# A change to a kernel

A Trainium2 kernel in raw Bass. Each change is traced through the code before it is run; then its result is given, and at the end why.

## The inputs

The reference program's inputs, by name, type and shape:

~~~text
L0_attn_x: float32 [2, 1024, 512]
L0_attn_Wu: float32 [512, 512]
L0_attn_bu: float32 [512]
L0_attn_Wv: float32 [512, 512]
L0_attn_bv: float32 [512]
L0_attn_Wg1: float32 [128, 512]
L0_attn_bg1: float32 [128]
L0_attn_Wg2: float32 [512, 128]
L0_attn_bg2: float32 [512]
L0_attn_conv_w: float32 [512, 1, 3]
L0_attn_conv_b: float32 [512]
L0_ffn_gate_weight: float32 [8, 512]
L0_ffn_wi: float32 [8, 512, 2048]
L0_ffn_wo: float32 [8, 2048, 512]
~~~

## The kernel

This version passes the check below. Parts that the changes do not touch are left out, as marked.

~~~python
from contextlib import ExitStack
import concourse.bass as bass
from concourse import mybir
ALU = mybir.AluOpType
ACT = mybir.ActivationFunctionType
F32 = mybir.dt.float32
F32R = mybir.dt.float32r
BF16 = mybir.dt.bfloat16
I32 = mybir.dt.int32
AX_X = mybir.AxisListType.X
P = 128
BATCH, SEQ, D = 2, 1024, 512
T = BATCH * SEQ
TILES = T // P
DC = D // P
E, INTER = 8, 2048
CAP = 320
SLOTS = E * CAP
PARTS = [(0, 128), (128, 128), (256, 64)]
WIDTHS = (208, *range(224, CAP, 16), CAP)
GROUP = 4
GROUPS = TILES // GROUP
GT = GROUP * P
UNIT = 512
UNITS = INTER // UNIT
HALF = 256
STEPS = INTER // HALF
ICS = HALF // P
DH = D // 4
ROW = D + 4
W_COL, STD_COL, MEAN_COL, TOKEN_COL = range(D, ROW)
EPS = 1e-5
KB = 1024
GATE0, BU0, BV0, BG20, CB0, BG10, CW0, SMALL = 0, 32, 36, 40, 44, 48, 49, 64
def build_kernel(nc, x, wuT, wvT, wg1T, wg2T, small_in, wi, wo, out):
    x_tiles = x.rearrange("b (n p) d -> p (b n) d", p=P)
    out_tiles = out[0:T, :].rearrange("(n p) d -> p n d", p=P)
    disp = nc.dram_tensor("disp", [SLOTS + T, ROW], F32, kind="Internal").ap()
    x1 = nc.dram_tensor("x1", [T + SLOTS, D], F32, kind="Internal").ap()
    with ExitStack() as ctx:
        base = (nc.sbuf_base + 31) // 32 * 32
        top = [base]
        def at(name, shape, dt, offset):
            return nc.alloc_sbuf_tensor_at(name, shape, dt, offset=offset)
        def size(shape, dt):
            n = 2 if dt is BF16 else 4
            for s in shape[1:]:
                n *= s
            return (n + 31) // 32 * 32
        def put(name, shape, dt):
            t = at(name, shape, dt, top[0])
            top[0] += size(shape, dt)
            return t
        a_xt = top[0]
        xt = put("xt", [P, TILES, D], F32)
        a_xn = top[0]
        xn = put("xn", [P, TILES, ROW], F32)
        wu = [put(f"wu{k}", [P, DC, D], F32R) for k in "hl"]
        wv = [put(f"wv{k}", [P, DC, D], F32R) for k in "hl"]
        wg1 = [put(f"wg1{k}", [P, DC, DH], F32R) for k in "hl"]
        wg2 = [put(f"wg2{k}", [P, D], F32R) for k in "hl"]
        ident = put("ident", [P, P], F32)
# ... lines 63 to 67 left out
        small = put("small", [P, SMALL], F32)
# ... lines 69 to 82 left out
        shared = top[0]
# ... lines 84 to 97 left out
        ffn_top = top[0]
        top[0] = a_gel
        zeros = put("zeros", [P, SLOTS // P // 4 * TOKEN_COL], F32)
        xTt = put("xTt", [P, 2, DC, GT], F32)
        lgT = put("lgT", [E, GT], F32)
        each = [P, E, GROUP]
        lg = put("lg", each, F32)
# ... lines 105 to 107 left out
        t4 = put("t4", [P, 2, 9, GROUP], F32)
        before = put("before", [P, GROUPS + 1, E], BF16)
        so_far = put("so_far", [P, E], F32)
        assert top[0] <= ffn_top
        xr = at("xr", [P, len(PARTS), D], F32, a_xn)
        eotok = at("eotok", [P, len(PARTS), D], F32, a_xn + size(xr.shape, F32))
        raw_u = [at(f"raw_u{k}", [P, DC, D], F32, a_xt + 8 * KB * k) for k in range(2)]
        raw_g1 = at("raw_g1", [P, DC, DH], F32, a_xt + 16 * KB)
        raw_g2 = at("raw_g2", [P, D], F32, a_xt + 18 * KB)
        top[0] = shared
        xT = put("xT", [P, DC, SEQ + 2], F32)
        xTh = put("xTh", [P, 2, DC, GT], F32R)
        xTl = put("xTl", [P, 2, DC, GT], F32R)
        glh = put("glh", [P, 2, DC, GT], F32R)
        gll = put("gll", [P, 2, DC, GT], F32R)
        hh = put("hh", [P, GT], F32R)
        hl = put("hl", [P, GT], F32R)
        gate = put("gate", [P, GT], F32)
        ug = put("ug", [P, GT], F32)
        vg = [put(f"vg{k}", [P, GT], F32) for k in range(2)]
        convT = put("convT", [P, DC, GT], F32)
        assert max(top[0], ffn_top) <= nc.sbuf_usable_end, (top[0], ffn_top, nc.sbuf_usable_end)
        acc = [ctx.enter_context(nc.psum_tensor(f"acc{k}", [P, 512], F32)) for k in range(4)]
        psH = [ctx.enter_context(nc.psum_tensor(f"psH{k}", [P, 512], F32)) for k in range(2)]
        psT = [ctx.enter_context(nc.psum_tensor(f"psT{k}", [P, 512], F32)) for k in range(2)]
# ... lines 133 to 135 left out
        def sem(name):
            return ctx.enter_context(nc.semaphore(name))
# ... lines 138 to 186 left out
        layers = [Layer(0), Layer(1)]
        x_tile = [sem(f"x_tile{j}") for j in range(GROUP)]
        x_in = [sem(f"x_in{g}") for g in range(1, GROUPS)]
        small_loaded = sem("small_loaded")
# ... lines 191 to 203 left out
        n_rstd = sem("n_rstd")
        n_xn = sem("n_xn")
# ... lines 206 to 209 left out
        n_xTl = sem("n_xTl")
        p_ring = sem("p_ring")
        a_h = sem("a_h")
        d_hh = sem("d_hh")
        d_hl = sem("d_hl")
        a_gate = sem("a_gate")
        d_ug = sem("d_ug")
        d_vg = sem("d_vg")
        d_glob = sem("d_glob")
# ... lines 219 to 222 left out
        d_conv = sem("d_conv")
        p_conv = sem("p_conv")
        d_addc = sem("d_addc")
        p_uv = sem("p_uv")
        d_addu = sem("d_addu")
        block = ctx.enter_context(nc.Block())
        HELD = [(0, psT[0]), (2, psH[1]), (1, psT[1])]
        RING = 1 + 3 * DC
        @block.sync
        def _(sp):
            sp.dma_start(small[:, :], small_in).then_inc(small_loaded, 16)
            for j in range(GROUP):
                sp.dma_start(xt[:, j, :], x_tiles[:, j, :]).then_inc(x_tile[j], 16)
            for g in range(1, GROUPS):
                sp.dma_start(xt[:, g * GROUP:(g + 1) * GROUP, :],
# ... lines 238 to 405 left out
        def _(act):
            copy = ACT.Copy
            for n, s in enumerate(layers):
                act.sem_inc(s.gelu_done, ICS)
                act.sem_inc(s.eoT_done, 1)
                def norm(g, rstd_sem, xn_sem, tiles=GROUP):
                    act.wait_ge(rstd_sem, 2 * (g + 1))
                    for t in range(g * GROUP, g * GROUP + tiles):
                        ins = act.activation(xn[:, t, 0:D], xt[:, t, :], ACT.Identity,
                                             bias=shift[:, t:t + 1], scale=rstd[:, t:t + 1])
                    ins.then_inc(xn_sem, 1)
                def copy_tokens(g, s=s):
                    for c in range(DC):
                        act.wait_ge(s.xT_done, DC * g + c + 1)
                        if c == 0 and g >= 2:
                            act.wait_ge(s.logits_done, g - 1)
                        act.activation(xTt[:, g % 2, c, :], psT[c % 2][:, :], copy).then_inc(s.xT_copied, 1)
                def exps(g, s=s):
                    act.wait_ge(s.diff_done, g + 1)
# ... lines 425 to 427 left out
                for g in range(GROUPS):
                    if n == 1 and g >= 2:
                        norm(g, s.rstd_done, s.xn_done)
                    copy_tokens(g)
                    if n == 0 and g + 1 < GROUPS:
                        norm(g + 1, s.rstd_done, s.xn_done)
                    if g >= 2:
# ... lines 435 to 504 left out
                def place(g):
                    return 1 + (g % 2) * GT
                def copy_xT(g):
                    if g == 2:
                        act.wait_ge(d_tap, 2 * DC)
                    if g == 3:
                        act.wait_ge(d_conv, 2 * DC)
                    for c in range(DC):
                        act.wait_ge(n_T, DC * g + c + 1)
                        act.activation(xT[:, c, place(g):place(g) + GT], psT[c % 2][:, :], copy).then_inc(n_xT, 1)
                def split_xT(g):
                    act.wait_ge(n_xT, DC * (g + 1))
                    if g >= 2:
                        act.wait_ge(p_ring, RING * (g - 1))
                    for c in range(DC):
                        act.activation(xTh[:, g % 2, c, :], xT[:, c, place(g):place(g) + GT],
                                       copy).then_inc(n_xTh, 1)
                def conv_mid(g):
                    if g >= 1:
                        act.wait_ge(p_conv, GROUP * g)
                    for c in range(DC):
                        act.activation(convT[:, c, :], xT[:, c, place(g):place(g) + GT], ACT.Identity,
                                       bias=small[:, CB0 + c:CB0 + c + 1],
                                       scale=small[:, CW0 + 3 * c + 1:CW0 + 3 * c + 2]).then_inc(a_conv, 1)
                def relu(g):
                    act.wait_ge(p_ring, RING * g + 1)
                    if g >= 1:
                        act.wait_ge(d_glob, DC * g)
                    act.activation(ug[:, :], acc[(RING * g) % 4][:, :], ACT.Relu,
                                   bias=small[:, BG10:BG10 + 1]).then_inc(a_h, 1)
                def glob_hi(i):
                    g, c = divmod(i, DC)
                    act.wait_ge(d_glob, i + 1)
                    if g >= 2:
                        act.wait_ge(p_uv, GROUP * (g - 1))
                    act.activation(glh[:, g % 2, c, :], vg[c % 2][:, :], copy).then_inc(a_glh, 1)
                norm(0, n_rstd, n_xn, GROUP // 2)
                copy_xT(0)
                split_xT(0)
                relu(0)
                for g in range(GROUPS):
                    for c in range(DC):
                        i = DC * g + c
                        u = RING * g + 1 + 3 * c
                        if c == 3 and g + 1 < GROUPS:
                            copy_xT(g + 1)
                        act.wait_ge(p_ring, u + 1)
                        if i >= 1:
                            act.wait_ge(d_vg, i)
                        act.activation(gate[:, :], acc[u % 4][:, :], ACT.Sigmoid,
                                       bias=small[:, BG20 + c:BG20 + c + 1]).then_inc(a_gate, 1)
                        if c >= 1:
                            glob_hi(i - 1)
                        if c == 1:
                            conv_mid(g)
                        if c == 2 and g + 1 < GROUPS:
                            norm(g + 1, n_rstd, n_xn)
                    if g + 1 < GROUPS:
                        split_xT(g + 1)
                        relu(g + 1)
                    glob_hi(DC * g + DC - 1)
                    if g >= 2:
                        norm(g - 2, nxt.rstd_done, nxt.xn_done)
        @block.vector
        def _(dve):
            seq = [0]
            def then(ins):
                ins.then_inc(dve_seq, 1)
                seq[0] += 1
            def settle():
                dve.wait_ge(dve_seq, seq[0])
            def lo(out, full, hi):
                return dve.tensor_tensor(out, full, hi.bitcast(F32), ALU.subtract)
            def moments(g, var_sem, loaded):
                q = slice(g * GROUP, (g + 1) * GROUP)
                for j in range(GROUP):
                    if loaded and (j == 0 or loaded[j] is not loaded[j - 1]):
                        dve.wait_ge(loaded[j], 16)
                    then(dve.bn_stats(stats[:, j, :], xt[:, g * GROUP + j, :]))
                settle()
                for j in range(GROUP):
                    then(dve.bn_aggr(mv[:, g * GROUP + j, :], stats[:, j, :]))
                settle()
                then(dve.tensor_scalar(neg_mean[:, q], mv[:, q, 0], -1.0, None, ALU.mult))
                settle()
                dve.tensor_scalar(var[:, q], mv[:, q, 1], EPS, None, ALU.add).then_inc(var_sem, 1)
            def norm_half(rstd_sem, xn0_sem):
                dve.wait_ge(rstd_sem, 1)
                for t in range(GROUP // 2, GROUP):
                    ins = dve.tensor_scalar(xn[:, t, 0:D], xt[:, t, :], mv[:, t, 0:1], rstd[:, t:t + 1],
                                            ALU.subtract, ALU.mult)
                ins.then_inc(xn0_sem, 1)
            by_t = "p e t -> p t e"
            def over(a, k):
                return t4[:, a, k:k + 1, :].to_broadcast(each)
# ... lines 600 to 625 left out
            def rows(g, s):
                a = g % 2
                q = slice(g * GROUP, (g + 1) * GROUP)
                dve.wait_ge(s.rank_done, g + 1)
                dve.tensor_tensor(r8[:, a], ps_rank[a].rearrange("p (e t) -> p e t", e=E), ohb[:, a],
                                  ALU.mult).then_inc(s.rank_used, 1)
                dve.wait_ge(s.exp_done, g + 1)
                then(dve.tensor_reduce(t4[:, a, 2, :], sel[:, a].rearrange(by_t), AX_X, ALU.add))
                dve.wait_ge(s.rank_used, g + 1)
                then(dve.tensor_reduce(t4[:, a, 4, :], r8[:, a].rearrange(by_t), AX_X, ALU.add))
                settle()
                then(dve.reciprocal(t4[:, a, 3, :], t4[:, a, 2, :]))
                then(dve.tensor_scalar(t4[:, a, 6, :], t4[:, a, 4, :], float(CAP), None, ALU.is_le))
                then(dve.tensor_tensor(t4[:, a, 7, :], t4[:, a, 4, :], t4[:, a, 5, :], ALU.add))
                settle()
                then(dve.tensor_tensor(t4[:, a, 8, :], t4[:, a, 7, :], spare[:, q], ALU.subtract))
                then(dve.scalar_tensor_tensor(xn[:, q, W_COL], t4[:, a, 3, :], 0.5, t4[:, a, 6, :],
                                              ALU.mult, ALU.mult))
                settle()
                then(dve.tensor_tensor(t4[:, a, 8, :], t4[:, a, 8, :], t4[:, a, 6, :], ALU.mult))
                settle()
                dve.tensor_tensor(to_row[:, q], t4[:, a, 8, :], spare[:, q], ALU.add).then_inc(s.rows_done, 1)
            def all_taken(s):
                dve.wait_ge(s.rank_done, GROUPS + 1)
                dve.tensor_copy(taken[:, :], ps_logit[0][:, 0:E]).then_inc(s.taken_done, 1)
            def start_count(s):
                then(dve.memset(so_far[:, :], 0.0))
                dve.memset(before[:, 0, :], 0.0).then_inc(s.before_done, 1)
            dve.memset(zeros[:, :], 0.0).then_inc(dve_const, 1)
            then(dve.memset(one_col[:, :], 1.0))
            for n, s in enumerate(layers):
                dve.sem_inc(s.ht_lo, 2)
                dve.sem_inc(s.out_dve, 3)
                start_count(s)
                if n == 0:
                    moments(0, s.var_done, x_tile)
                    norm_half(s.rstd_done, s.xn_done0)
                    for g in range(1, GROUPS):
                        moments(g, s.var_done, [x_in[g - 1]] * GROUP)
                    dve.wait_ge(pool_const, 10)
                for g in range(GROUPS):
                    choose(g, s)
                    if g >= 1:
                        rows(g - 1, s)
                rows(GROUPS - 1, s)
# ... lines 671 to 738 left out
                nxt = layers[1]
                def place(g):
                    return 1 + (g % 2) * GT
                def xT_lo(g):
                    for c in range(DC):
                        dve.wait_ge(n_xTh, DC * g + c + 1)
                        if c == 0 and g >= 2:
                            dve.wait_ge(p_ring, RING * (g - 1))
                        lo(xTl[:, g % 2, c, :], xT[:, c, place(g):place(g) + GT],
                           xTh[:, g % 2, c, :]).then_inc(n_xTl, 1)
                def split_h(g):
                    dve.wait_ge(a_h, g + 1)
                    dve.tensor_copy(hh[:, :], ug[:, :]).then_inc(d_hh, 1)
                    dve.wait_ge(d_hh, g + 1)
                    lo(hl[:, :], ug[:, :], hh[:, :]).then_inc(d_hl, 1)
                def glob_lo(i):
                    g, c = divmod(i, DC)
                    dve.wait_ge(a_glh, i + 1)
                    lo(gll[:, g % 2, c, :], vg[c % 2][:, :], glh[:, g % 2, c, :]).then_inc(d_gll, 1)
                def chain(g, c):
                    i = DC * g + c
                    u = RING * g + 1 + 3 * c
                    dve.wait_ge(a_gate, i + 1)
                    dve.wait_ge(p_ring, u + 2)
                    if c == 0:
                        dve.wait_ge(d_hl, g + 1)
                    else:
                        dve.wait_ge(d_glob, i)
                    dve.scalar_tensor_tensor(ug[:, :], acc[(u + 1) % 4][:, :], small[:, BU0 + c:BU0 + c + 1],
                                             gate[:, :], ALU.add, ALU.mult).then_inc(d_ug, 1)
                    if i >= 1:
                        glob_lo(i - 1)
                    dve.wait_ge(d_ug, i + 1)
                    start = 0.0 if g % 2 == 0 else carry[:, c:c + 1]
                    then(dve.tensor_tensor_scan(ug[:, :], one_col[:, :].to_broadcast([P, GT]), ug[:, :],
                                                start, ALU.mult, ALU.add))
                    dve.wait_ge(p_ring, u + 3)
                    dve.scalar_tensor_tensor(vg[c % 2][:, :], acc[(u + 2) % 4][:, :],
                                             small[:, BV0 + c:BV0 + c + 1],
                                             gate[:, :], ALU.add, ALU.mult).then_inc(d_vg, 1)
                    settle()
                    dve.wait_ge(d_vg, i + 1)
                    if g % 2 == 0:
                        then(dve.tensor_copy(carry[:, c:c + 1], ug[:, GT - 1:GT]))
                    dve.tensor_tensor(vg[c % 2][:, :], vg[c % 2][:, :], ug[:, :], ALU.mult).then_inc(d_glob, 1)
                def tap(g, k):
                    q = place(g) + k - 1
                    if k == 0:
                        dve.wait_ge(n_pad, 2)
                    else:
                        dve.wait_ge(n_xT, DC * (g + 2 - g % 2))
                    for c in range(DC):
                        dve.wait_ge(d_tap if k else a_conv, DC * g + c + 1)
                        dve.scalar_tensor_tensor(
                            convT[:, c, :], xT[:, c, q:q + GT],
                            small[:, CW0 + 3 * c + k:CW0 + 3 * c + k + 1], convT[:, c, :],
                            ALU.mult, ALU.add).then_inc(d_conv if k else d_tap, 1)
                def add_conv(g):
                    for w in range(GROUP * g, GROUP * (g + 1)):
                        dve.wait_ge(p_conv, w + 1)
                        dve.tensor_tensor(xt[:, w, :], psT[w % 2][:, :], xt[:, w, :], ALU.add).then_inc(d_addc, 1)
                def add_uv(w):
                    dve.wait_ge(p_uv, w + 1)
                    dve.wait_ge(d_addc, w + 1)
                    dve.tensor_tensor(xt[:, w, :], psH[w % 2][:, :], xt[:, w, :], ALU.add).then_inc(d_addu, 1)
                def next_moments(g):
                    dve.wait_ge(d_addu, GROUP * (g + 1))
                    moments(g, nxt.var_done, None)
                moments(0, n_var, x1_tile)
# ... lines 808 to 810 left out
                for g in range(GROUPS):
                    more = g + 1 < GROUPS
                    for c in range(DC):
                        chain(g, c)
                        if c == 0:
                            if g >= 2:
                                add_uv(GROUP * (g - 2) + 3)
                            if g >= 1:
                                add_conv(g - 1)
                        elif g >= 1:
                            add_uv(GROUP * (g - 1) + c - 1)
                        if c == 1 and more:
                            moments(g + 1, n_var, [x1_in[g]] * GROUP)
                        if c == 2:
                            tap(g, 0)
                            if g >= 2:
                                next_moments(g - 2)
                        if c == 3:
                            if more:
                                xT_lo(g + 1)
                                split_h(g + 1)
                            tap(g, 2)
                glob_lo(DC * GROUPS - 1)
                add_uv(GROUP * (GROUPS - 2) + 3)
                next_moments(GROUPS - 2)
                add_conv(GROUPS - 1)
                for j in range(GROUP):
                    add_uv(GROUP * (GROUPS - 1) + j)
                next_moments(GROUPS - 1)
        @block.tensor
        def _(pe):
            def product(out, lhs, rhs, first, last):
                (lh, ll), (rh, rl) = lhs, rhs
                pe.matmul(out, lh, rh, start=first, stop=False)
                pe.matmul(out, lh, rl, start=False, stop=False)
                return pe.matmul(out, ll, rh, start=False, stop=last)
            pe.wait_ge(pool_const, 10)
            for n, s in enumerate(layers):
                pe.sem_inc(s.h_ready, 2 * ICS)
                pe.sem_inc(s.mm2_done, 2)
                def turn(g, s=s):
                    pe.wait_ge(s.xn_done, g + 1)
                    if g == 0 and s is layers[0]:
                        pe.wait_ge(s.xn_done0, 1)
                    for c in range(DC):
                        i = DC * g + c
                        if i >= 2:
                            pe.wait_ge(s.xT_copied, i - 1)
                        for j in range(GROUP):
                            ins = pe.transpose(psT[c % 2][:, j * P:(j + 1) * P],
                                               xn[:, GROUP * g + j, c * P:(c + 1) * P], ident[:, :])
                        ins.then_inc(s.xT_done, 1)
                def logits(g, s=s):
                    pe.wait_ge(s.xT_copied, DC * g + DC)
                    if g == 0:
                        pe.wait_ge(small_loaded, 16)
                    if g >= 2:
                        pe.wait_ge(s.lg_copied, g - 1)
                    for c in range(DC):
                        ins = pe.matmul(ps_logitT[g % 2], small[:, GATE0 + c * E:GATE0 + (c + 1) * E],
                                        xTt[:, g % 2, c, :], start=(c == 0), stop=(c == DC - 1))
                    ins.then_inc(s.logits_done, 1)
                def logits_by_tokens(g, s=s):
                    pe.wait_ge(s.lgT_copied, g + 1)
                    for j in range(GROUP):
                        ins = pe.transpose(ps_logit[g % 2][:, j * E:(j + 1) * E], lgT[:, j * P:(j + 1) * P],
                                           ident[0:E, 0:E])
                    ins.then_inc(s.lg_turned, 1)
                def ranks(g, s=s):
                    a = g % 2
                    out = ps_rank[a].rearrange("p (e t) -> p e t", e=E)
                    pe.wait_ge(s.oh_done, g + 1)
                    pe.wait_ge(s.before_done, g + 1)
                    if g >= 2:
                        pe.wait_ge(s.rank_used, g - 1)
                    pe.matmul(out, tri[:, :], ohb[:, a], start=True, stop=False)
                    for k in range(1, GROUP):
                        pe.matmul(out[:, :, k:], ones[:, :], ohb[:, a, :, 0:GROUP - k], start=False, stop=False)
                    pe.matmul(out, ones[:, :], before[:, g, :].unsqueeze(2).to_broadcast(each),
                              start=False, stop=True).then_inc(s.rank_done, 1)
                turn(0)
                for g in range(GROUPS):
                    logits(g)
                    if g + 1 < GROUPS:
                        turn(g + 1)
                    logits_by_tokens(g)
                    if g >= 1:
                        ranks(g - 1)
                ranks(GROUPS - 1)
# ... lines 900 to 974 left out
                    at_width(e, pe.value_load(taken[0:1, bass.ds(e, 1)]), WIDTHS)
                if n == 1:
                    break
                used = [0]
                def bank():
                    u = used[0]
                    if u >= 4:
                        g, k = divmod(u - 4, RING)
                        if k == 0:
                            pe.wait_ge(a_h, g + 1)
                        else:
                            c, kind = divmod(k - 1, 3)
                            pe.wait_ge((a_gate, d_ug, d_vg)[kind], DC * g + c + 1)
                    used[0] += 1
                    return acc[u % 4][:, :]
                turned = []
                def turn_bank(freed_by, value):
                    k = len(turned)
                    if k >= 2:
                        pe.wait_ge(*turned[k - 2])
                    turned.append((freed_by, value))
                    return psT[k % 2]
                def turn_group(g):
                    pe.wait_ge(n_xn, g + 1)
                    if g == 0:
                        pe.wait_ge(n_xn0, 1)
                    for c in range(DC):
                        to = turn_bank(n_xT, DC * g + c + 1)
                        for j in range(GROUP):
                            ins = pe.transpose(to[:, j * P:(j + 1) * P],
                                               xn[:, GROUP * g + j, c * P:(c + 1) * P], ident[:, :])
                        ins.then_inc(n_T, 1)
                def turn_conv(g):
                    pe.wait_ge(d_conv, DC * (g + 1))
                    for j in range(GROUP):
                        to = turn_bank(d_addc, GROUP * g + j + 1)
                        for c in range(DC):
                            ins = pe.transpose(to[:, c * P:(c + 1) * P], convT[:, c, j * P:(j + 1) * P],
                                               ident[:, :])
                        ins.then_inc(p_conv, 1)
                def times_wu(g, j):
                    w = GROUP * g + j
                    a = g % 2
                    if j == 0:
                        pe.wait_ge(d_gll, DC * (g + 1))
                    if w >= 2:
                        pe.wait_ge(d_addu, w - 1)
                    q = slice(j * P, (j + 1) * P)
                    for c in range(DC):
                        ins = product(psH[j % 2][:, :], (glh[:, a, c, q], gll[:, a, c, q]),
                                      (wu[0][:, c, :], wu[1][:, c, :]), c == 0, c == DC - 1)
                    ins.then_inc(p_uv, 1)
                def hidden(g):
                    a = g % 2
                    pe.wait_ge(n_xTl, DC * (g + 1))
                    to = bank()
                    for c in range(DC):
                        ins = product(to, (wg1[0][:, c, :], wg1[1][:, c, :]), (xTh[:, a, c, :], xTl[:, a, c, :]),
                                      c == 0, c == DC - 1)
                    ins.then_inc(p_ring, 1)
                def projection(g, w, c):
                    a = g % 2
                    to = bank()
                    r = slice(c * P, (c + 1) * P)
                    for k in range(DC):
                        ins = product(to, (w[0][:, k, r], w[1][:, k, r]), (xTh[:, a, k, :], xTl[:, a, k, :]),
                                      k == 0, k == DC - 1)
                    ins.then_inc(p_ring, 1)
                turn_group(0)
                pe.wait_ge(g_lo, 2)
                pe.wait_ge(uv_lo, 2 * DC)
                hidden(0)
                for g in range(GROUPS):
                    for c in range(DC):
                        if c == 0:
                            pe.wait_ge(d_hl, g + 1)
                        to = bank()
                        r = slice(c * P, (c + 1) * P)
                        product(to, (wg2[0][:, r], wg2[1][:, r]), (hh[:, :], hl[:, :]), True, True).then_inc(p_ring, 1)
                        projection(g, wu, c)
                        projection(g, wv, c)
                        if g >= 1:
                            if c == 0:
                                turn_conv(g - 1)
                            times_wu(g - 1, c)
                        if c == 2 and g + 1 < GROUPS:
                            turn_group(g + 1)
                    if g + 1 < GROUPS:
                        hidden(g + 1)
                turn_conv(GROUPS - 1)
                for j in range(GROUP):
                    times_wu(GROUPS - 1, j)
def kernel(L0_attn_x, L0_attn_Wu, L0_attn_bu, L0_attn_Wv, L0_attn_bv, L0_attn_Wg1, L0_attn_bg1, L0_attn_Wg2,
           L0_attn_bg2, L0_attn_conv_w, L0_attn_conv_b, L0_ffn_gate_weight, L0_ffn_wi, L0_ffn_wo):
    import numpy as np
    import concourse.bacc as bacc
# ... lines 1071 to 1074 left out
    small = np.zeros((P, SMALL), np.float32)
# ... lines 1076 to 1094 left out
    for name, a in arrays.items():
        a = np.ascontiguousarray(a)
        sent[f"in_{name}"] = a
        args.append(nc.dram_tensor(f"in_{name}", a.shape, mybir.dt.from_np(a.dtype), kind="ExternalInput").ap())
    out = nc.dram_tensor("out_x", (T + SLOTS, D), F32, kind="ExternalOutput").ap()
# ... lines 1100 to 1102 left out
~~~

## The check

Each version is built for the chip and then run in the instruction-level simulator with its race detector on. The run must end, and the outputs must be finite and agree with the reference within bounds. A version can fail by a data race, a semaphore race, a deadlock, NaN or inf, wrong values, a read of memory that it has not written, or a refusal by the build. The simulator fills memory that was never written with NaN and refuses most reads of bytes that still belong to an earlier tile.

## Change 1, to the kernel above

~~~diff
--- before.py
+++ after.py
@@ -98,7 +98,28 @@
         ffn_top = top[0]
         top[0] = a_gel
         zeros = put("zeros", [P, SLOTS // P // 4 * TOKEN_COL], F32)
-        xTt = put("xTt", [P, 2, DC, GT], F32)
+        xr = at("xr", [P, len(PARTS), D], F32, a_xn)
+        eotok = at("eotok", [P, len(PARTS), D], F32, a_xn + size(xr.shape, F32))
+        raw_u = [at(f"raw_u{k}", [P, DC, D], F32, a_xt + 8 * KB * k) for k in range(2)]
+        raw_g1 = at("raw_g1", [P, DC, DH], F32, a_xt + 16 * KB)
+        raw_g2 = at("raw_g2", [P, D], F32, a_xt + 18 * KB)
+        top[0] = shared
+        xT = put("xT", [P, DC, SEQ + 2], F32)
+        glh = put("glh", [P, 2, DC, GT], F32R)
+        a_xTt = top[0]
+        assert a_xTt >= shared + 32 * KB
+        xTh = [put("xTh0", [P, DC, GT], F32R)]
+        xTl = [put("xTl0", [P, DC, GT], F32R)]
+        xTh += [put("xTh1", [P, DC, GT], F32R)]
+        xTl += [put("xTl1", [P, DC, GT], F32R)]
+        gll = put("gll", [P, 2, DC, GT], F32R)
+        hid = put("hid", [P, GT], F32)
+        hh = put("hh", [P, GT], F32R)
+        hl = put("hl", [P, GT], F32R)
+        gate = put("gate", [P, GT], F32)
+        ug = put("ug", [P, GT], F32)
+        vg = [put(f"vg{k}", [P, GT], F32) for k in range(2)]
+        xTt = at("xTt", [P, 2, DC, GT], F32, a_xTt)
         lgT = put("lgT", [E, GT], F32)
         each = [P, E, GROUP]
         lg = put("lg", each, F32)
@@ -108,24 +129,6 @@
         t4 = put("t4", [P, 2, 9, GROUP], F32)
         before = put("before", [P, GROUPS + 1, E], BF16)
         so_far = put("so_far", [P, E], F32)
-        assert top[0] <= ffn_top
-        xr = at("xr", [P, len(PARTS), D], F32, a_xn)
-        eotok = at("eotok", [P, len(PARTS), D], F32, a_xn + size(xr.shape, F32))
-        raw_u = [at(f"raw_u{k}", [P, DC, D], F32, a_xt + 8 * KB * k) for k in range(2)]
-        raw_g1 = at("raw_g1", [P, DC, DH], F32, a_xt + 16 * KB)
-        raw_g2 = at("raw_g2", [P, D], F32, a_xt + 18 * KB)
-        top[0] = shared
-        xT = put("xT", [P, DC, SEQ + 2], F32)
-        xTh = put("xTh", [P, 2, DC, GT], F32R)
-        xTl = put("xTl", [P, 2, DC, GT], F32R)
-        glh = put("glh", [P, 2, DC, GT], F32R)
-        gll = put("gll", [P, 2, DC, GT], F32R)
-        hh = put("hh", [P, GT], F32R)
-        hl = put("hl", [P, GT], F32R)
-        gate = put("gate", [P, GT], F32)
-        ug = put("ug", [P, GT], F32)
-        vg = [put(f"vg{k}", [P, GT], F32) for k in range(2)]
-        convT = put("convT", [P, DC, GT], F32)
         assert max(top[0], ffn_top) <= nc.sbuf_usable_end, (top[0], ffn_top, nc.sbuf_usable_end)
         acc = [ctx.enter_context(nc.psum_tensor(f"acc{k}", [P, 512], F32)) for k in range(4)]
         psH = [ctx.enter_context(nc.psum_tensor(f"psH{k}", [P, 512], F32)) for k in range(2)]
@@ -228,6 +231,16 @@
         block = ctx.enter_context(nc.Block())
         HELD = [(0, psT[0]), (2, psH[1]), (1, psT[1])]
         RING = 1 + 3 * DC
+        def i_gate(g, c):
+            return 1 + RING * g + 3 * c
+        def i_u(g, c):
+            return i_gate(g, c) + 1
+        def i_v(g, c):
+            return i_gate(g, c) + (3 if c == DC - 1 and g < GROUPS - 1 else 2)
+        def i_h(g):
+            return i_u(g - 1, DC - 1) + 1 if g else 0
+        def convT(g, c):
+            return xn[:, GROUP * g + c, 0:D]
         @block.sync
         def _(sp):
             sp.dma_start(small[:, :], small_in).then_inc(small_loaded, 16)
@@ -428,7 +441,8 @@
                 for g in range(GROUPS):
                     if n == 1 and g >= 2:
                         norm(g, s.rstd_done, s.xn_done)
-                    copy_tokens(g)
+                    if n == 0 or g >= 2:
+                        copy_tokens(g)
                     if n == 0 and g + 1 < GROUPS:
                         norm(g + 1, s.rstd_done, s.xn_done)
                     if g >= 2:
@@ -515,22 +529,20 @@
                 def split_xT(g):
                     act.wait_ge(n_xT, DC * (g + 1))
                     if g >= 2:
-                        act.wait_ge(p_ring, RING * (g - 1))
-                    for c in range(DC):
-                        act.activation(xTh[:, g % 2, c, :], xT[:, c, place(g):place(g) + GT],
+                        act.wait_ge(p_ring, i_v(g - 2, DC - 1) + 1)
+                    for c in range(DC):
+                        act.activation(xTh[g % 2][:, c, :], xT[:, c, place(g):place(g) + GT],
                                        copy).then_inc(n_xTh, 1)
                 def conv_mid(g):
-                    if g >= 1:
-                        act.wait_ge(p_conv, GROUP * g)
-                    for c in range(DC):
-                        act.activation(convT[:, c, :], xT[:, c, place(g):place(g) + GT], ACT.Identity,
+                    for c in range(DC):
+                        act.activation(convT(g, c), xT[:, c, place(g):place(g) + GT], ACT.Identity,
                                        bias=small[:, CB0 + c:CB0 + c + 1],
                                        scale=small[:, CW0 + 3 * c + 1:CW0 + 3 * c + 2]).then_inc(a_conv, 1)
                 def relu(g):
-                    act.wait_ge(p_ring, RING * g + 1)
+                    act.wait_ge(p_ring, i_h(g) + 1)
                     if g >= 1:
-                        act.wait_ge(d_glob, DC * g)
-                    act.activation(ug[:, :], acc[(RING * g) % 4][:, :], ACT.Relu,
+                        act.wait_ge(d_hl, g)
+                    act.activation(hid[:, :], acc[i_h(g) % 4][:, :], ACT.Relu,
                                    bias=small[:, BG10:BG10 + 1]).then_inc(a_h, 1)
                 def glob_hi(i):
                     g, c = divmod(i, DC)
@@ -543,28 +555,34 @@
                 split_xT(0)
                 relu(0)
                 for g in range(GROUPS):
+                    more = g + 1 < GROUPS
                     for c in range(DC):
                         i = DC * g + c
-                        u = RING * g + 1 + 3 * c
-                        if c == 3 and g + 1 < GROUPS:
-                            copy_xT(g + 1)
-                        act.wait_ge(p_ring, u + 1)
+                        act.wait_ge(p_ring, i_gate(g, c) + 1)
                         if i >= 1:
                             act.wait_ge(d_vg, i)
-                        act.activation(gate[:, :], acc[u % 4][:, :], ACT.Sigmoid,
+                        act.activation(gate[:, :], acc[i_gate(g, c) % 4][:, :], ACT.Sigmoid,
                                        bias=small[:, BG20 + c:BG20 + c + 1]).then_inc(a_gate, 1)
-                        if c >= 1:
+                        if i >= 1:
                             glob_hi(i - 1)
+                        if c == 0:
+                            conv_mid(g)
                         if c == 1:
-                            conv_mid(g)
-                        if c == 2 and g + 1 < GROUPS:
-                            norm(g + 1, n_rstd, n_xn)
-                    if g + 1 < GROUPS:
-                        split_xT(g + 1)
-                        relu(g + 1)
-                    glob_hi(DC * g + DC - 1)
-                    if g >= 2:
-                        norm(g - 2, nxt.rstd_done, nxt.xn_done)
+                            if more:
+                                norm(g + 1, n_rstd, n_xn)
+                        if c == 2:
+                            if more:
+                                copy_xT(g + 1)
+                                split_xT(g + 1)
+                            else:
+                                copy_tokens(0, nxt)
+                        if c == 3:
+                            if more:
+                                relu(g + 1)
+                            if g >= 2:
+                                norm(g - 2, nxt.rstd_done, nxt.xn_done)
+                glob_hi(DC * GROUPS - 1)
+                copy_tokens(1, nxt)
         @block.vector
         def _(dve):
             seq = [0]
@@ -656,15 +674,16 @@
             for n, s in enumerate(layers):
                 dve.sem_inc(s.ht_lo, 2)
                 dve.sem_inc(s.out_dve, 3)
-                start_count(s)
                 if n == 0:
+                    start_count(s)
                     moments(0, s.var_done, x_tile)
                     norm_half(s.rstd_done, s.xn_done0)
                     for g in range(1, GROUPS):
                         moments(g, s.var_done, [x_in[g - 1]] * GROUP)
                     dve.wait_ge(pool_const, 10)
                 for g in range(GROUPS):
-                    choose(g, s)
+                    if n == 0 or g >= 1:
+                        choose(g, s)
                     if g >= 1:
                         rows(g - 1, s)
                 rows(GROUPS - 1, s)
@@ -743,28 +762,31 @@
                     for c in range(DC):
                         dve.wait_ge(n_xTh, DC * g + c + 1)
                         if c == 0 and g >= 2:
-                            dve.wait_ge(p_ring, RING * (g - 1))
-                        lo(xTl[:, g % 2, c, :], xT[:, c, place(g):place(g) + GT],
-                           xTh[:, g % 2, c, :]).then_inc(n_xTl, 1)
+                            dve.wait_ge(p_ring, i_v(g - 2, DC - 1) + 1)
+                        lo(xTl[g % 2][:, c, :], xT[:, c, place(g):place(g) + GT],
+                           xTh[g % 2][:, c, :]).then_inc(n_xTl, 1)
                 def split_h(g):
                     dve.wait_ge(a_h, g + 1)
-                    dve.tensor_copy(hh[:, :], ug[:, :]).then_inc(d_hh, 1)
+                    dve.tensor_copy(hh[:, :], hid[:, :]).then_inc(d_hh, 1)
                     dve.wait_ge(d_hh, g + 1)
-                    lo(hl[:, :], ug[:, :], hh[:, :]).then_inc(d_hl, 1)
+                    lo(hl[:, :], hid[:, :], hh[:, :]).then_inc(d_hl, 1)
                 def glob_lo(i):
                     g, c = divmod(i, DC)
                     dve.wait_ge(a_glh, i + 1)
                     lo(gll[:, g % 2, c, :], vg[c % 2][:, :], glh[:, g % 2, c, :]).then_inc(d_gll, 1)
+                def adds(w):
+                    dve.wait_ge(p_conv, w + 1)
+                    dve.tensor_tensor(xt[:, w, :], psT[w % 2][:, :], xt[:, w, :], ALU.add).then_inc(d_addc, 1)
+                    dve.wait_ge(p_uv, w + 1)
+                    dve.wait_ge(d_addc, w + 1)
+                    dve.tensor_tensor(xt[:, w, :], psH[w % 2][:, :], xt[:, w, :], ALU.add).then_inc(d_addu, 1)
                 def chain(g, c):
                     i = DC * g + c
-                    u = RING * g + 1 + 3 * c
                     dve.wait_ge(a_gate, i + 1)
-                    dve.wait_ge(p_ring, u + 2)
-                    if c == 0:
-                        dve.wait_ge(d_hl, g + 1)
-                    else:
+                    dve.wait_ge(p_ring, i_u(g, c) + 1)
+                    if i >= 1:
                         dve.wait_ge(d_glob, i)
-                    dve.scalar_tensor_tensor(ug[:, :], acc[(u + 1) % 4][:, :], small[:, BU0 + c:BU0 + c + 1],
+                    dve.scalar_tensor_tensor(ug[:, :], acc[i_u(g, c) % 4][:, :], small[:, BU0 + c:BU0 + c + 1],
                                              gate[:, :], ALU.add, ALU.mult).then_inc(d_ug, 1)
                     if i >= 1:
                         glob_lo(i - 1)
@@ -772,8 +794,12 @@
                     start = 0.0 if g % 2 == 0 else carry[:, c:c + 1]
                     then(dve.tensor_tensor_scan(ug[:, :], one_col[:, :].to_broadcast([P, GT]), ug[:, :],
                                                 start, ALU.mult, ALU.add))
-                    dve.wait_ge(p_ring, u + 3)
-                    dve.scalar_tensor_tensor(vg[c % 2][:, :], acc[(u + 2) % 4][:, :],
+                    if GROUP * (g - 1) + c >= 1:
+                        adds(GROUP * (g - 1) + c - 1)
+                    if c == DC - 1 and g + 1 < GROUPS:
+                        split_h(g + 1)
+                    dve.wait_ge(p_ring, i_v(g, c) + 1)
+                    dve.scalar_tensor_tensor(vg[c % 2][:, :], acc[i_v(g, c) % 4][:, :],
                                              small[:, BV0 + c:BV0 + c + 1],
                                              gate[:, :], ALU.add, ALU.mult).then_inc(d_vg, 1)
                     settle()
@@ -790,17 +816,9 @@
                     for c in range(DC):
                         dve.wait_ge(d_tap if k else a_conv, DC * g + c + 1)
                         dve.scalar_tensor_tensor(
-                            convT[:, c, :], xT[:, c, q:q + GT],
-                            small[:, CW0 + 3 * c + k:CW0 + 3 * c + k + 1], convT[:, c, :],
+                            convT(g, c), xT[:, c, q:q + GT],
+                            small[:, CW0 + 3 * c + k:CW0 + 3 * c + k + 1], convT(g, c),
                             ALU.mult, ALU.add).then_inc(d_conv if k else d_tap, 1)
-                def add_conv(g):
-                    for w in range(GROUP * g, GROUP * (g + 1)):
-                        dve.wait_ge(p_conv, w + 1)
-                        dve.tensor_tensor(xt[:, w, :], psT[w % 2][:, :], xt[:, w, :], ALU.add).then_inc(d_addc, 1)
-                def add_uv(w):
-                    dve.wait_ge(p_uv, w + 1)
-                    dve.wait_ge(d_addc, w + 1)
-                    dve.tensor_tensor(xt[:, w, :], psH[w % 2][:, :], xt[:, w, :], ALU.add).then_inc(d_addu, 1)
                 def next_moments(g):
                     dve.wait_ge(d_addu, GROUP * (g + 1))
                     moments(g, nxt.var_done, None)
@@ -812,30 +830,25 @@
                     more = g + 1 < GROUPS
                     for c in range(DC):
                         chain(g, c)
-                        if c == 0:
-                            if g >= 2:
-                                add_uv(GROUP * (g - 2) + 3)
-                            if g >= 1:
-                                add_conv(g - 1)
-                        elif g >= 1:
-                            add_uv(GROUP * (g - 1) + c - 1)
-                        if c == 1 and more:
+                        if c == 0 and more:
                             moments(g + 1, n_var, [x1_in[g]] * GROUP)
+                        if c == 1:
+                            tap(g, 0)
                         if c == 2:
-                            tap(g, 0)
+                            if more:
+                                xT_lo(g + 1)
                             if g >= 2:
                                 next_moments(g - 2)
                         if c == 3:
-                            if more:
-                                xT_lo(g + 1)
-                                split_h(g + 1)
                             tap(g, 2)
                 glob_lo(DC * GROUPS - 1)
-                add_uv(GROUP * (GROUPS - 2) + 3)
+                adds(GROUP * (GROUPS - 1) - 1)
                 next_moments(GROUPS - 2)
-                add_conv(GROUPS - 1)
+                start_count(nxt)
                 for j in range(GROUP):
-                    add_uv(GROUP * (GROUPS - 1) + j)
+                    if j == 2:
+                        choose(0, nxt)
+                    adds(GROUP * (GROUPS - 1) + j)
                 next_moments(GROUPS - 1)
         @block.tensor
         def _(pe):
@@ -844,6 +857,13 @@
                 pe.matmul(out, lh, rh, start=first, stop=False)
                 pe.matmul(out, lh, rl, start=False, stop=False)
                 return pe.matmul(out, ll, rh, start=False, stop=last)
+            turned = []
+            def turn_bank(freed_by, value):
+                k = len(turned)
+                if k >= 2:
+                    pe.wait_ge(*turned[k - 2])
+                turned.append((freed_by, value))
+                return psT[k % 2]
             pe.wait_ge(pool_const, 10)
             for n, s in enumerate(layers):
                 pe.sem_inc(s.h_ready, 2 * ICS)
@@ -853,17 +873,18 @@
                     if g == 0 and s is layers[0]:
                         pe.wait_ge(s.xn_done0, 1)
                     for c in range(DC):
-                        i = DC * g + c
-                        if i >= 2:
-                            pe.wait_ge(s.xT_copied, i - 1)
+                        to = turn_bank(s.xT_copied, DC * g + c + 1)
                         for j in range(GROUP):
-                            ins = pe.transpose(psT[c % 2][:, j * P:(j + 1) * P],
+                            ins = pe.transpose(to[:, j * P:(j + 1) * P],
                                                xn[:, GROUP * g + j, c * P:(c + 1) * P], ident[:, :])
                         ins.then_inc(s.xT_done, 1)
                 def logits(g, s=s):
                     pe.wait_ge(s.xT_copied, DC * g + DC)
                     if g == 0:
-                        pe.wait_ge(small_loaded, 16)
+                        if s is layers[0]:
+                            pe.wait_ge(small_loaded, 16)
+                        else:
+                            pe.wait_ge(d_vg, DC * GROUPS)
                     if g >= 2:
                         pe.wait_ge(s.lg_copied, g - 1)
                     for c in range(DC):
@@ -888,12 +909,14 @@
                         pe.matmul(out[:, :, k:], ones[:, :], ohb[:, a, :, 0:GROUP - k], start=False, stop=False)
                     pe.matmul(out, ones[:, :], before[:, g, :].unsqueeze(2).to_broadcast(each),
                               start=False, stop=True).then_inc(s.rank_done, 1)
-                turn(0)
+                if n == 0:
+                    turn(0)
                 for g in range(GROUPS):
-                    logits(g)
-                    if g + 1 < GROUPS:
-                        turn(g + 1)
-                    logits_by_tokens(g)
+                    if n == 0 or g >= 1:
+                        logits(g)
+                        if g + 1 < GROUPS:
+                            turn(g + 1)
+                        logits_by_tokens(g)
                     if g >= 1:
                         ranks(g - 1)
                 ranks(GROUPS - 1)
@@ -975,25 +998,14 @@
                     at_width(e, pe.value_load(taken[0:1, bass.ds(e, 1)]), WIDTHS)
                 if n == 1:
                     break
-                used = [0]
-                def bank():
-                    u = used[0]
+                used = []
+                def bank(freed_by, value):
+                    u = len(used)
                     if u >= 4:
-                        g, k = divmod(u - 4, RING)
-                        if k == 0:
-                            pe.wait_ge(a_h, g + 1)
-                        else:
-                            c, kind = divmod(k - 1, 3)
-                            pe.wait_ge((a_gate, d_ug, d_vg)[kind], DC * g + c + 1)
-                    used[0] += 1
+                        pe.wait_ge(*used[u - 4])
+                    used.append((freed_by, value))
                     return acc[u % 4][:, :]
-                turned = []
-                def turn_bank(freed_by, value):
-                    k = len(turned)
-                    if k >= 2:
-                        pe.wait_ge(*turned[k - 2])
-                    turned.append((freed_by, value))
-                    return psT[k % 2]
+                turned.clear()
                 def turn_group(g):
                     pe.wait_ge(n_xn, g + 1)
                     if g == 0:
@@ -1004,14 +1016,14 @@
                             ins = pe.transpose(to[:, j * P:(j + 1) * P],
                                                xn[:, GROUP * g + j, c * P:(c + 1) * P], ident[:, :])
                         ins.then_inc(n_T, 1)
-                def turn_conv(g):
-                    pe.wait_ge(d_conv, DC * (g + 1))
-                    for j in range(GROUP):
-                        to = turn_bank(d_addc, GROUP * g + j + 1)
-                        for c in range(DC):
-                            ins = pe.transpose(to[:, c * P:(c + 1) * P], convT[:, c, j * P:(j + 1) * P],
-                                               ident[:, :])
-                        ins.then_inc(p_conv, 1)
+                def turn_conv(g, j):
+                    if j == 0:
+                        pe.wait_ge(d_conv, DC * (g + 1))
+                    to = turn_bank(d_addc, GROUP * g + j + 1)
+                    for c in range(DC):
+                        ins = pe.transpose(to[:, c * P:(c + 1) * P], convT(g, c)[:, j * P:(j + 1) * P],
+                                           ident[:, :])
+                    ins.then_inc(p_conv, 1)
                 def times_wu(g, j):
                     w = GROUP * g + j
                     a = g % 2
@@ -1027,43 +1039,51 @@
                 def hidden(g):
                     a = g % 2
                     pe.wait_ge(n_xTl, DC * (g + 1))
-                    to = bank()
-                    for c in range(DC):
-                        ins = product(to, (wg1[0][:, c, :], wg1[1][:, c, :]), (xTh[:, a, c, :], xTl[:, a, c, :]),
+                    to = bank(a_h, g + 1)
+                    for c in range(DC):
+                        ins = product(to, (wg1[0][:, c, :], wg1[1][:, c, :]), (xTh[a][:, c, :], xTl[a][:, c, :]),
                                       c == 0, c == DC - 1)
                     ins.then_inc(p_ring, 1)
-                def projection(g, w, c):
+                def projection(g, w, c, freed_by):
                     a = g % 2
-                    to = bank()
+                    to = bank(freed_by, DC * g + c + 1)
                     r = slice(c * P, (c + 1) * P)
                     for k in range(DC):
-                        ins = product(to, (w[0][:, k, r], w[1][:, k, r]), (xTh[:, a, k, :], xTl[:, a, k, :]),
+                        ins = product(to, (w[0][:, k, r], w[1][:, k, r]), (xTh[a][:, k, :], xTl[a][:, k, :]),
                                       k == 0, k == DC - 1)
                     ins.then_inc(p_ring, 1)
+                nxt = layers[1]
                 turn_group(0)
                 pe.wait_ge(g_lo, 2)
                 pe.wait_ge(uv_lo, 2 * DC)
                 hidden(0)
                 for g in range(GROUPS):
+                    more = g + 1 < GROUPS
                     for c in range(DC):
                         if c == 0:
                             pe.wait_ge(d_hl, g + 1)
-                        to = bank()
+                        to = bank(a_gate, DC * g + c + 1)
                         r = slice(c * P, (c + 1) * P)
                         product(to, (wg2[0][:, r], wg2[1][:, r]), (hh[:, :], hl[:, :]), True, True).then_inc(p_ring, 1)
-                        projection(g, wu, c)
-                        projection(g, wv, c)
+                        projection(g, wu, c, d_ug)
+                        if c == DC - 1 and more:
+                            hidden(g + 1)
+                        projection(g, wv, c, d_vg)
+                        if c == 2:
+                            if more:
+                                turn_group(g + 1)
+                            else:
+                                turn(0, nxt)
                         if g >= 1:
-                            if c == 0:
-                                turn_conv(g - 1)
+                            turn_conv(g - 1, c)
                             times_wu(g - 1, c)
-                        if c == 2 and g + 1 < GROUPS:
-                            turn_group(g + 1)
-                    if g + 1 < GROUPS:
-                        hidden(g + 1)
-                turn_conv(GROUPS - 1)
                 for j in range(GROUP):
+                    turn_conv(GROUPS - 1, j)
                     times_wu(GROUPS - 1, j)
+                    if j == 1:
+                        turn(1, nxt)
+                        logits(0, nxt)
+                        logits_by_tokens(0, nxt)
 def kernel(L0_attn_x, L0_attn_Wu, L0_attn_bu, L0_attn_Wv, L0_attn_bv, L0_attn_Wg1, L0_attn_bg1, L0_attn_Wg2,
            L0_attn_bg2, L0_attn_conv_w, L0_attn_conv_b, L0_ffn_gate_weight, L0_ffn_wi, L0_ffn_wo):
     import numpy as np
~~~

### Trace

1. Hunks, in order.
- Layout: `xr`, `eotok`, `raw_*` move up unchanged. `xTh`/`xTl` become lists of two. `hid` is new, `convT` leaves the allocator. `xTt` lies at `a_xTt` over `xTh0`/`xTl0`; `lgT` to `so_far` follow `vg`. `top[0] <= ffn_top` goes.
- Helpers `i_gate`, `i_u`, `i_v`, `i_h`; `convT(g, c)` is `xn[:, GROUP*g+c, 0:D]`.
- ACT: copy_tokens(0) and (1) of layer 1 move into attention; split, relu and conv move; `conv_mid` loses its `p_conv` wait, and `relu` writes `hid`.
- DVE: `add_conv`/`add_uv` become `adds`, inside `chain`; `split_h` also; start_count and choose(0) of layer 1 move forward.
- PE: `turned` is shared and cleared; `bank` takes its releaser; hidden(g+1) precedes the last v; conversion turns go one per c; turn(0), turn(1), logits(0) of layer 1 move forward.

2. Does the space fit? From `shared`: `xT` 4·1026·4 = 16416, `glh` 16384, so `a_xTt` is shared+32800 and the assert against 32768 holds. The four x halves add 8192 each (65568), `gll` 81952, seven 2048-byte tiles 96288, `lgT` 98336, then small tiles. The old end was 94240 + 8192 = 102432. The new sum stays below that unless the left-out small tiles exceed 4 KB; each holds tens or hundreds of bytes by its uses.

3. Does `xTt` collide? It is 16384 bytes: `xTt[:,0]` is `xTh0`, `xTt[:,1]` is `xTl0`. Group 3 uses `xTh[1]`, `xTl[1]`. copy_tokens(0, nxt) waits `xT_done` 1, from turn(0, nxt), which PE issues after v(3,2); group 2's matmuls complete earlier, since the Trainium skill's TensorE page has matmuls complete in program order. copy_tokens(1) is later still. `zeros` at `a_gel` against `xTt` in layer 0 depends on left-out lines 84 to 97.

4. Ring numbers. g=0: hidden 0; triples 1–3, 4–6, 7–9; gate 10, u 11, hidden(1) 12, v 13. `i_v(0,3)` = 10+3 = 13, `i_h(1)` = 11+1 = 12, `i_gate(1,0)` = 14. g=3: gate 49, u 50, v 51, no hidden. PE's call order gives the same indices, so `acc[i % 4]` agrees. Releases: 12 waits `used[8]` (d_ug 3), 13 waits d_vg 3, 16 waits a_h 2, 17 waits d_vg 4. All come from earlier work.

5. Does `split_h(1)` inside chain(0,3) block? It waits a_h 2; ACT issues relu(1) at c=3 after gate(0,3), waiting p_ring 13. hidden(1) waits n_xTl 8, from xT_lo(1) after chain(0,2), fed by copy_xT(1) and split_xT(1) at ACT c=2, fed by turn_group(1) at PE c=2, fed by norm(1) at c=1 and moments(1) at c=0. Acyclic. `hh`/`hl` are overwritten only after a_h 2, behind the gate(0,3) matmul in PE order. `hid` is rewritten after `act.wait_ge(d_hl, g)`. The removed d_hl wait in `chain` guarded `ug`, which hidden no longer uses; `ug` reuse keeps `d_glob` i.

6. `convT` in `xn`: conv_mid(g) overwrites tiles that turn_group(g) read. copy_xT(g) waited `n_T` for all four c before it on ACT, which closes that. Columns D and up are untouched. Later norm(g, nxt) rewrites these tiles; it waits rstd_done, downstream of `next_moments` waiting d_addu 4(g+1), and `adds` waited p_conv. That replaces the removed wait.

7. Overwrite of `xT`. copy_xT(2) at ACT g=1 c=2 waits d_tap 8, from tap(1,0) at DVE g=1 c=1, after tap(0,2); VectorE is strict FIFO by the Trainium skill. tap(1,0) needs conv_mid(1), at ACT g=1 c=0. copy_xT(3) waits d_conv 8, tap(1,2), at g=1 c=3. split_xT(2) and xT_lo(2) wait p_ring 14, past v(0,3). tap(2,2) wants n_xT 16, supplied in g=2 c=2.

8. psT parity and releases. k=0–3 group 0, 4–7 group 1, 8 and 9 conversion tiles 0 and 1, 10–13 group 2, 14 and 15 tiles 2 and 3. w=0 on bank 0, w=1 on bank 1: `psT[w % 2]` agrees. k=10, 11 wait d_addc 1 and 2, from adds(0) in chain(1,1) and adds(1) in chain(1,2); the latter needs gate and u(1,2), issued before turn_group(2). k=14 waits n_xT 11. In g=3, turn(0, nxt) waits d_addc 9, 10 from chain(3,1) and chain(3,2): same pattern. At the tail, turn(1) waits d_addc 13, 14, and conversion (3,2) waits xT_copied 7. Group sizes are even, so c % 2 holds in layer 1 too.

9. `adds(w)` in chain(g,c) takes w = 4(g-1)+c-1, made at PE (g, c-1), or (g-1, 3) for c=0. Trip g=1 c=1: w=0; times_wu(0,0) needs d_gll 4, glob_lo(3) in chain(1,0), fed by glob_hi(3) at ACT i=4. Last trip: w=10, then 11 after the loop, then 12–15. next_moments(0) at g=2 c=2 needs d_addu 4, and chain(2,0) did adds(3). psH reuse waits `d_addu` w-1. `glh` reuse at glob_hi(8) waits p_uv 4, made in PE g=1 c=3.

10. Early routing of layer 1. norm(0) runs at ACT g=2 c=3, norm(1) at g=3 c=3, giving xn_done 2 before turn(1). logits(0, nxt) waits xT_copied 4 and `d_vg` 16, which follows the last reads of all four `acc` banks. Does `logits_by_tokens` harm psH? The bank of `ps_logit` is on left-out lines 133 to 135; the d_vg wait suits `acc`. `choose` is left out, so whether it leans on another engine is undecided here. On its visible sems, choose(0) falls after adds(13), matching PE's place after times_wu(3,1).

11. choose(0) now precedes adds(14), adds(15): could ranks(0) hit a psH bank early? ranks(0) comes after logits_by_tokens(1), which waits lgT_copied 2. That count follows choose(1), behind adds(15), if `choose` makes that copy; this part rests on unseen lines.

12. Layer 1 loop: choose(0), copy_tokens(0), (1), turn(0), logits(0) are each skipped once, matching the earlier calls. copy_tokens(2) waits logits_done 1, already given. turn(2) waits xn_done 3, from norm(2) in ACT's g=2. start_count runs once per layer, so before_done keeps its count. `before` and `so_far` lie beyond the live `vg`. `turned.clear()` comes after layer 0's FFN, and the two first turns wait n_xn, downstream of it.

13. Weighing: no printed line yields a race or cycle. The riskiest new access is the `xTt` write over `xTh0`, closed by `act.wait_ge(s.xT_done, ...)` behind group 2's matmuls. Residual doubt lies in `a_gel` against `zeros`, the bank of `ps_logit`, and `choose`. The forecast is a pass.

Verdict before the run: it passes the check (chance of passing: 77 in 100).

### Result

The version passed the check.

## Why change 1 passed

A near version deadlocked:

~~~text
DeadlockException: Deadlock detected!
simulate(): machine quiescent with 55 timeline(s) still parked — deadlock:
  core 0 I-1255: parked on SemWait { wait: SyncWait { sync_type: semaphore, id: 226, ant_name: Some("n_T"), wait_mode: sem_ge_imm, wait_value: Some(10), wait_reg: None }, receive_overhead_ns: 8 }
  core 0 I-2465: parked on SemWait { wait: SyncWait { sync_type: semaphore, id: 235, ant_name: Some("a_gate"), wait_mode: sem_ge_imm, wait_value: Some(7), wait_reg: None }, receive_overhead_ns: 11 }
[cut]
~~~

From that version to this one (the hunks that bear on the fault; 4 others are left out):

~~~diff
--- before.py
+++ after.py
@@ -571,9 +571,10 @@
                             if more:
                                 norm(g + 1, n_rstd, n_xn)
+                        if c == 2:
+                            if more:
                                 copy_xT(g + 1)
+                                split_xT(g + 1)
                             else:
                                 copy_tokens(0, nxt)
-                        if c == 2 and more:
-                            split_xT(g + 1)
                         if c == 3:
                             if more:
@@ -1069,12 +1070,12 @@
                             hidden(g + 1)
                         projection(g, wv, c, d_vg)
-                        if g >= 1:
-                            turn_conv(g - 1, c)
-                            times_wu(g - 1, c)
-                        if c == 1:
+                        if c == 2:
                             if more:
                                 turn_group(g + 1)
                             else:
                                 turn(0, nxt)
+                        if g >= 1:
+                            turn_conv(g - 1, c)
+                            times_wu(g - 1, c)
                 for j in range(GROUP):
                     turn_conv(GROUPS - 1, j)
~~~

The order most easily broken is the two-bank `psT` ring shared by `turn_conv`, `turn_group` and the adds. In this version PE makes turn 8 and 9 from conversion tiles 0 and 1, then `turn_group(2)` at c=2 as turns 10 to 13. Turn 11 waits for d_addc 2, from `adds(1)` inside `chain(1,2)`. That needs a_gate 7, and ACT issues that sigmoid before `copy_xT(2)`, which now stands under `if c == 2:`. The gate, u and v matmuls of (1,2) are already issued on PE, so nothing needs turn 11 first.

In the near version `copy_xT(2)` and `turn_group(2)` stood at c=1. The message shows the two ends: n_T 10 is `copy_xT(2)` at its second chunk, and a_gate 7 is `chain(1,2)`. ACT waited for turn 11; by the code PE's turn 11 waited for d_addc 2; `adds(1)` came behind the a_gate wait of `chain(1,2)`; that wait needed the sigmoid queued behind `copy_xT(2)`. The PE wait is not among the printed entries, so that link is read from the code.

The deciding rule is from the code: each engine issues its list in order, and a reused bank waits for its previous reader. Placing `turn_group` before `turn_conv(g - 1, c)` of c=2 also keeps `psT[c % 2]` in step.

The trace in hindsight. The forecast was right. Step 8 decided it: it numbered the `psT` turns, found that turns 10 and 11 wait for d_addc 1 and 2, and saw that gate and u(1,2) are issued before `turn_group(2)`. That is the link that failed in the near version. It did not spell out that ACT issues gate(1,2) before `copy_xT(2)`, though step 5 walks that placement for group 1.



Steps 3, 10 and 11 left `a_gel`, the bank of `ps_logit` and `choose` open on left-out lines; step 2 sized the left-out small tiles by guess. The pass settles these for the simulator, not for the chip.

To carry over. When work on a shared bank ring moves between loop trips, number the ring's turns and check that each releaser can run with only the instructions already issued ahead of the waiting ones on every engine.
